# Cross-attention block followed by a low-rank GELU feed-forward block

A Trainium2 kernel in raw Bass, and a series of changes to it. Each change is traced through the code, then its result is given.

The kernel normalises 4096 rows of `x`, runs 16-head cross-attention over 77 context rows with a clamped softmax, stores the sum with the residual in `y_dram`, and then runs a normalised low-rank GELU feed-forward on it. The first phase walks `NA` = 16 blocks of 256 rows through `pairs(NA, body)`, and the second walks `NB` = 8 blocks of 512 rows through `body2`; work on neighbouring blocks overlaps. SyncE issues most of the loads and stores, TensorE the matmuls and transposes into the PSUM banks, ScalarE most of the high float32r halves, `Exp` and GELU, VectorE most of the low halves, statistics and reductions, and GpSimd further elementwise steps. Most products run as three passes over high and low halves listed in `PASSES`. Order between engines is written by hand as a semaphore increment and a `wait_ge` on a count that is either fixed or computed from the block and tile number.

## The inputs

The reference program's inputs, by name, type and shape:

~~~text
x: float32 [2, 2048, 512]
ctx_768: float32 [2, 77, 384]
L0_xattn_Wq: float32 [512, 512]
L0_xattn_bq: float32 [512]
L0_xattn_Wk: float32 [384, 512]
L0_xattn_bk: float32 [512]
L0_xattn_Wv: float32 [384, 512]
L0_xattn_bv: float32 [512]
L0_xattn_Wo: float32 [512, 512]
L0_xattn_bo: float32 [512]
L0_ffn_U1: float32 [512, 128]
L0_ffn_V1: float32 [128, 2048]
L0_ffn_b1: float32 [2048]
L0_ffn_U2: float32 [2048, 128]
L0_ffn_V2: float32 [128, 512]
L0_ffn_b2: float32 [512]
~~~

## The kernel

This version passes the check below. Parts that the changes do not touch are left out, as marked.

~~~python
import concourse.bass as bass
from concourse import mybir
from contextlib import ExitStack
F32 = mybir.dt.float32
F32R = mybir.dt.float32r
ALU = mybir.AluOpType
ACT = mybir.ActivationFunctionType
AX = mybir.AxisListType
P = 128
B, S, D = 2, 2048, 512
KV, CKV = 77, 384
H = 16
DH = D // H
GH = P // DH
G = H // GH
GW = GH * KV
HKV = H * KV
NCH = -(-HKV // P)
KD = D // P
KC = CKV // P
R, FF = 128, 2048
NFF = FF // P
EPS = 1e-5
CLAMP = 10000.0
SCALE = DH ** -0.5
PIECES = [(h, c) for h in range(H) for c in range(NCH) if c * P < (h + 1) * KV and (c + 1) * P > h * KV]
def head_at(q):
    return (q % G) * GH + q // G
NP = len(PIECES)
TA = 256
NA = B * S // TA
TPB = S // P
TB = 512
UB = TB // P
NB = B * S // TB
def num(j, b, d=0):
    return 2 * j + (b + d)
def there(total, j, b, d):
    return not isinstance(j, int) or 0 <= 2 * j + b + d < total
def shift(j, b, d):
    return j + (b + d) // 2, (b + d) % 2
def is_block(n, j, b):
    return isinstance(j, int) and 2 * j + b == n
def until(eng, sem, value):
    if not isinstance(value, int) or value > 0:
        eng.wait_ge(sem, value)
def pairs(total, body):
    for j in range(total // 2 + 1):
        body(j)
def xattn_ffn(nc, x, ctx, wq, bq, wk, bk, wv, bv, wo, bo, u1, v1, b1, u2, v2, b2, out):
    x_t = x.rearrange("b (t p) d -> (b t) p d", p=P)
    y_dram = nc.dram_tensor("y_between", [B * S, D], F32).ap()
# ... lines 53 to 56 left out
    with stack:
        def sb(name, shape, dt=F32):
            return stack.enter_context(nc.sbuf_tensor(name, shape, dt))
        def sem(name):
            return stack.enter_context(nc.semaphore(name))
# ... lines 62 to 122 left out
        bank = [stack.enter_context(nc.psum_tensor(f"bank{i}", [P, 512], F32)) for i in range(4, 8)]
        ps_s = stack.enter_context(nc.psum_tensor("ps_s", [P, 4, 512], F32))
# ... lines 125 to 162 left out
        PASSES = ((0, 0), (0, 1), (1, 0))
        def tile_row(j, b, u):
            return 2 * j + (b * TPB + u)
        def piece_rows(h, c):
            first, end = max(h * KV, c * P), min((h + 1) * KV, (c + 1) * P)
            return first - c * P, first - h * KV, end - first
        block = stack.enter_context(nc.Block())
        wq_half = lambda w, half: w[:, :, half * D // 2:(half + 1) * D // 2]
        TURNS, DOWNS = (4, 6, 8, 10), (5, 7, 9, 11)
        ADDS, STATS, NORMS = (1, 5, 9, 13), (5, 7, 9, 10), (12, 13, 14, 15)
        EARLY = 4
        def final(j, b, c):
            return is_block(NB - 1, j, b) and c == NFF - 1
        def early(j, b, c):
            return is_block(0, j, b) and c < EARLY
        @block.sync
        def _(sp):
            def held(value):
# ... lines 181 to 191 left out
            for half in range(2):
                sp.dma_start(wq_half(wq_f, half),
                             wq_half(wq.rearrange("(k p) n -> p k n", p=P), half)).then_inc(in_wq[half], 16)
            sp.dma_start(wv_f, wv.rearrange("(k p) n -> p k n", p=P)).then_inc(in_wv, 16)
            load_x(0, 1)
# ... lines 197 to 201 left out
            for q, (h, c) in enumerate(PIECES):
                p0, kv0, n = piece_rows(h, c)
                sp.dma_start(vrows[p0:p0 + n, :, q, :],
                             v_f[kv0:kv0 + n, :, head_at(h) * DH:(head_at(h) + 1) * DH]).then_inc(v_placed, 16)
                if q == NP // 2:
                    load_x(2, 0)
            def load_ffn():
                sp.wait_ge(k_full, 1)
                sp.dma_start(v1_f, v1).then_inc(in_ffn, 16)
                sp.dma_start(u2_f, u2.rearrange("(k p) n -> p k n", p=P)).then_inc(in_ffn, 16)
                sp.dma_start(u1_f, u1.rearrange("(k p) n -> p k n", p=P)).then_inc(in_ffn, 16)
                sp.dma_start(v2_f, v2).then_inc(in_ffn, 16)
            def load_y(j, b):
                until(sp, outs[b], 16 * UB * (j - 1))
                if is_block(2, j, b):
                    sp.wait_ge(ffn_lo[3], 1)
                sp.dma_start(y_of(j, b), y_b[j + b * (S // TB), :, :, :]).then_inc(in_y[b], 16)
            def body(j):
                for b in range(2):
                    if is_block(0, j, b):
                        sp.wait_ge(wo_lo, 1)
                    if is_block(3, j, b):
                        load_ffn()
                    if there(NA, j, b, 3) and not (is_block(0, j, b) or is_block(1, j, b)):
                        load_x(*shift(j, b, 3))
                    if is_block(NA - 2, j, b):
                        for k in range(2):
                            sp.wait_ge(y_out[k], 16 * (TB // TA))
                        sp.wait_ge(z_done, 2 * NA)
                        load_y(0, 0)
                    if is_block(NA, j, b):
                        for k in range(2, 4):
                            sp.wait_ge(y_out[k], 16 * (TB // TA))
                        sp.wait_ge(ffn_lo[1], 1)
                        load_y(0, 1)
                    if there(NA, j, b, -2):
                        for u in range(2):
                            k = 2 * b + u
                            row = held(tile_row(j - 1, b, u))
                            sp.wait_ge(y_done, 2 * num(j, b, -2) + u + 1)
                            sp.dma_start(y_t[row, :, :], xb[:, k, :]).then_inc(y_out[k], 16)
                    if there(NA, j, b, 0):
                        for u in range(2):
                            k = 2 * b + u
                            row = held(tile_row(j, b, u))
                            until(sp, y_out[k], 16 * j)
                            sp.dma_start(xb[:, k, :], x_t[row, :, :]).then_inc(in_xb[k], 16)
            pairs(NA, body)
            for k in range(4):
                sp.wait_ge(y_out[k], 16 * (NA // 2))
            def body2(j):
                for b in range(2):
                    if there(NB, j, b, 2):
                        load_y(j + 1, b)
                    if there(NB, j, b, -1):
                        jj, bb = shift(j, b, -1)
                        for t in range(UB):
                            row = UB * jj + (bb * TPB + t)
                            sp.wait_ge(o2_done, UB * num(j, b, -1) + t + 1)
                            sp.dma_start(out_t[row, :, :], y_of(jj, bb)[:, t, :])\
                              .then_inc(outs[bb], 16)
            for j in range(NB // 2 + 1):
                body2(j)
            for b in range(2):
                sp.wait_ge(outs[b], 16 * UB * (NB // 2))
        @block.gpsimd
        def _(pool):
# ... lines 269 to 274 left out
            def rstd_of(j, b):
# ... lines 276 to 278 left out
                pool.tensor_tensor(var_e[:, 2 * b:2 * b + 2], mv[:, 2 * b:2 * b + 2, 1], eps_c[:, 0:2],
                                   ALU.add).then_inc(var_done, 1)
                pool.wait_ge(var_done, n + 1)
                pool.tensor_tensor(rstd[:, 2 * b:2 * b + 2], var_e[:, 2 * b:2 * b + 2], mhalf[:, 0:2],
# ... lines 283 to 286 left out
            pool.tensor_tensor(wq_half(wq_r[:, 1, :, :], 1), wq_half(wq_f, 1),
                               wq_half(wq_r[:, 0, :, :], 1).bitcast(F32), ALU.subtract).then_inc(wq_lo_pool, 1)
            rstd_of(0, 1)
            pool.wait_ge(wo_hi, 1)
            pool.tensor_tensor(wo_r[:, 1, :, :], wo_f, wo_r[:, 0, :, :].bitcast(F32),
                               ALU.subtract).then_inc(wo_lo, 1)
            def heads(t, k):
                return t[:, k, 0:HKV].rearrange("p (h w) -> p h w", h=H)
            def subtract_max(j, b, u):
                k = 2 * b + u
                pool.wait_ge(s_max, 2 * num(j, b) + u + 1)
                pool.tensor_tensor(heads(sc, k), heads(sc, k),
                                   smax[:, k, :].unsqueeze(2).broadcast_to([P, H, KV]),
# ... lines 300 to 312 left out
            def rstd2_of(j, b):
                n = 2 * j + b
                pool.wait_ge(mv2, UB * (n + 1))
                until(pool, z2_done, UB * n)
                pool.tensor_tensor(var_b[:, :, 0], mv_b[:, :, 1], eps_c[:, :], ALU.add).then_inc(var2, 1)
                pool.wait_ge(var2, n + 1)
                pool.tensor_tensor(rstd_b[:, :, 0], var_b[:, :, 0], mhalf[:, :], ALU.pow).then_inc(rstd2, 1)
            def body(j):
                for b in range(2):
                    if there(NA, j, b, -1):
                        normalise(*shift(j, b, -1), 1)
                    if is_block(1, j, b):
                        rstd_of(1, 1)
                    if there(NA, j, b, 0):
                        subtract_max(j, b, 0)
                    if is_block(NA - 1, j, b):
                        rstd2_of(0, 0)
                    if there(NA, j, b, -1):
                        x_plus_bo(*shift(j, b, -1), 0)
                        x_plus_bo(*shift(j, b, -1), 1)
                    if is_block(0, j, b):
                        rstd_of(1, 0)
                        normalise(0, 0, 0)
                    if there(NA, j, b, 0):
                        subtract_max(j, b, 1)
                        if not is_block(0, j, b):
                            normalise(j, b, 0)
                    if there(NA, j, b, 3) and not is_block(0, j, b):
                        rstd_of(*shift(j, b, 3))
            pairs(NA, body)
            def y_plus_b2(j, b, t):
                if is_block(0, j, b) and t == 0:
                    pool.wait_ge(in_b2, 16)
                pool.wait_ge(z2_done, UB * (2 * j + b) + t + 1)
                y = y_of(j, b)[:, t, :]
                pool.tensor_tensor(y, y, bias_row[:, :], ALU.add).then_inc(yb_done, 1)
            rstd2_of(0, 1)
            def body2(j):
                for b in range(2):
                    for c in range(NFF):
                        if c % 2 and there(NB, j, b, 0) and not final(j, b, c):
                            pool.wait_ge(h_hi_odd, 8 * num(j, b) + c // 2 + 1)
                            pool.tensor_tensor(hs[:, c % 4, 1, :], hg[:, c % 4, :],
                                               hs[:, c % 4, 0, :].bitcast(F32), ALU.subtract)\
                                .then_inc(h_lo_odd, 1)
                        if c == 11 and there(NB, j, b, 2):
                            rstd2_of(j + 1, b)
                        if c in ADDS and there(NB, j, b, 0):
                            y_plus_b2(j, b, ADDS.index(c))
            for j in range(NB // 2 + 1):
                body2(j)
        @block.scalar
        def _(act):
            for row, v in ((0, bq), (G, bk), (2 * G, b1)):
                n = v.shape[0] // P
                act.dma_start(bias_f[row:row + n, :], v.rearrange("(g p) -> g p", p=P)).then_inc(in_bias, 16)
            act.dma_start(bias_row[:, :], bv.partition_broadcast(P)).then_inc(in_bv, 16)
            def turned_z(j, b):
                n = 2 * j + b
                for u in range(2):
                    bk_ = z_bank(j, b, u)
                    act.wait_ge(zt_full, 2 * n + u + 1)
                    act.activation(zt[:, 0, :, u * P:(u + 1) * P],
                                   bk_[:, :].rearrange("p (k t) -> p k t", k=KD), ACT.Copy).then_inc(zt_hi, 1)
            def q_copy(j, b, half):
                n = 2 * j + b
                act.wait_ge(q_full, 2 * n + half + 1)
                for i in range(2):
                    g = 2 * half + i
                    last = act.activation(qt[:, b, g, :], B4[:, i * TA:(i + 1) * TA], ACT.Identity,
                                          bias=bq_c[:, g:g + 1])
                last.then_inc(q_done, 1)
            for half in range(2):
                act.wait_ge(in_wq[half], 16)
                act.activation(wq_half(wq_r[:, 0, :, :], half), wq_half(wq_f, half), ACT.Copy).then_inc(wq_hi, 1)
                if half == 0:
                    turned_z(0, 0)
            act.wait_ge(bias_ready, 1)
            q_copy(0, 0, 0)
            act.wait_ge(in_wo, 16)
            act.activation(wo_r[:, 0, :, :], wo_f, ACT.Copy).then_inc(wo_hi, 1)
            q_copy(0, 0, 1)
            turned_z(0, 1)
            def copy_probs(j, b, u, parts):
                s = 2 * (2 * j + b) + u
                for part in parts:
                    c0, bk_ = 4 * part, (B5, B6, B5)[part]
                    nch = min(4, NCH - c0)
                    act.wait_ge(pt_full, 3 * s + (part + 1))
                    act.activation(pt[:, c0:c0 + nch, u * P:(u + 1) * P],
                                   bk_[:, 0:nch * P].rearrange("p (c t) -> p c t", c=nch),
                                   ACT.Copy).then_inc(pt_copied, 1)
            def exponent(j, b, u):
                k = 2 * b + u
                act.wait_ge(s_sub, 2 * num(j, b) + u + 1)
                act.activation(sc[:, k, 0:HKV], sc[:, k, 0:HKV], ACT.Exp).then_inc(s_exp, 1)
            def heads_high(j, b):
                n = 2 * j + b
                for half, bk_ in ((0, B5), (1, B6)):
                    act.wait_ge(pv_full, 2 * n + half + 1)
                    act.activation(ot[:, 0, 2 * half:2 * half + 2, :],
                                   bk_[:, :].rearrange("p (g t) -> p g t", g=2), ACT.Copy).then_inc(ot_hi, 1)
            def ffn_high(i):
                hi, src = ((u1_r[:, 0, :, :], u1_f), (v1_r[:, 0, :], v1_f), (v2_r[:, 0, :], v2_f),
                           (u2_r[:, 0, :, :], u2_f))[i]
                act.activation(hi, src, ACT.Copy).then_inc(ffn_hi[i], 1)
            def turned_z2(j, b, t):
                act.wait_ge(z2t_full, UB * (2 * j + b) + t + 1)
                act.activation(z2t[:, 0, :, t * P:(t + 1) * P],
                               z2_bank(j, b, t).rearrange("p (k t) -> p k t", k=KD),
                               ACT.Copy).then_inc(z2t_hi, 1)
            def p1_high(j, b):
                act.wait_ge(p1_full, 2 * j + b + 1)
                act.activation(p1t[:, b, 0, :], p1_bank(j, b)[:, :], ACT.Copy).then_inc(p1_hi, 1)
            def body(j):
                for b in range(2):
                    before, after = there(NA, j, b, -1), there(NA, j, b, 1)
                    for u in range(2):
                        if before:
                            copy_probs(*shift(j, b, -1), u, (0, 1))
                        if is_block(NA, j, b) and u == 0:
                            ffn_high(1)
                            p1_high(0, 0)
                        if after:
                            q_copy(*shift(j, b, 1), u)
                        if before:
                            copy_probs(*shift(j, b, -1), u, (2,))
                        if u == 0 and is_block(0, j, b):
                            act.wait_ge(v_copied, 2)
                            act.dma_start(bias_row[:, :], bo.partition_broadcast(P)).then_inc(in_bo, 16)
                        if u == 0 and there(NA, j, b, 0):
                            exponent(j, b, 0)
                    if there(NA, j, b, 2):
                        turned_z(j + 1, b)
                    if is_block(NA - 2, j, b):
                        act.wait_ge(q_full, 2 * NA)
                        act.wait_ge(in_ffn, 4 * 16)
                        ffn_high(0)
                        ffn_high(2)
                        ffn_high(3)
                    if is_block(NA - 1, j, b):
                        turned_z2(0, 0, 0)
                        turned_z2(0, 0, 1)
                    if there(NA, j, b, 0):
                        exponent(j, b, 1)
                    if is_block(NA, j, b):
# ... lines 459 to 470 left out
            def gelu(j, b, c):
                n = NFF * num(j, b) + c
                act.wait_ge(h_full, n + 1)
                if not isinstance(j, int) or n >= 4:
                    if c % 2:
                        act.wait_ge(h_lo_odd, 8 * num(j, b) + (c + 1) // 2 - 2)
                    else:
                        act.wait_ge(h_lo, 8 * num(j, b) + c // 2 - 1)
                act.activation(hg[:, c % 4, :], ps_s[:, c % 4, :], ACT.Gelu_apprx_tanh,
                               bias=b1_c[:, c:c + 1]).then_inc(h_gelu, 1)
            pairs(NA, body)
            def q2_high(j, b):
                act.wait_ge(u2_done, NFF * (2 * j + b + 1))
                act.activation(q2t[:, 0, :], (B4, B5)[b][:, :], ACT.Copy).then_inc(q2_hi, 1)
            def body2(j):
                for b in range(2):
                    for c in range(NFF):
                        if there(NB, j, b, 0):
                            n = NFF * num(j, b) + c
                            if not early(j, b, c):
                                gelu(j, b, c)
                            if c % 2:
                                if not isinstance(j, int) or n >= 4:
                                    act.wait_ge(u2_done, n - 3)
                                act.wait_ge(h_gelu, n + 1)
                                act.activation(hs[:, c % 4, 0, :], hg[:, c % 4, :], ACT.Copy)\
                                   .then_inc(h_hi_odd, 1)
                        if c == 3 and there(NB, j, b, -1):
                            q2_high(*shift(j, b, -1))
                        if c in TURNS and there(NB, j, b, 1):
                            turned_z2(*shift(j, b, 1), TURNS.index(c))
                        if c == 13 and there(NB, j, b, 1):
                            p1_high(*shift(j, b, 1))
# ... lines 504 to 506 left out
        def _(dve):
            def norm_stats(j, b, u):
                k = 2 * b + u
                n = 2 * (2 * j + b) + u
                dve.wait_ge(in_x[k], 16 * (j + 1))
                until(dve, z_done, n - 3)
                dve.bn_stats(stats[:, k, :], xa[:, k, :]).then_inc(stats_done, 1)
                dve.wait_ge(stats_done, n + 1)
                dve.memset(stall[:, :], 0.0)
                dve.bn_aggr(mv[:, k, :], stats[:, k, :]).then_inc(mv_done, 1)
            def norm_z(j, b):
                n = 2 * j + b
                dve.wait_ge(rstd_done, n + 1)
                for u in range(2):
                    k = 2 * b + u
                    until(dve, zt_full, 2 * n + u - 1)
                    dve.tensor_scalar(z[:, u, :], xa[:, k, :], mv[:, k, 0:1], rstd[:, k:k + 1],
                                      ALU.subtract, ALU.mult).then_inc(z_done, 1)
            def turned_z(j, b):
                n = 2 * j + b
                for u in range(2):
                    bk_ = z_bank(j, b, u)
                    dve.wait_ge(zt_hi, 2 * n + u + 1)
                    dve.tensor_tensor(zt[:, 1, :, u * P:(u + 1) * P],
                                      bk_[:, :].rearrange("p (k t) -> p k t", k=KD),
                                      zt[:, 0, :, u * P:(u + 1) * P].bitcast(F32),
                                      ALU.subtract).then_inc(zt_lo, 1)
            def v_sum(b):
                dve.wait_ge(v_full, b + 1)
                dve.tensor_tensor(v_f[:, b, :], (B5, B7)[b][0:KV, :], bias_row[0:KV, :],
                                  ALU.add).then_inc(v_copied, 1)
            dve.wait_ge(ctx_turned, 1)
            dve.tensor_copy(once[:, 0:KC * B * KV], B7[:, 0:KC * B * KV]).then_inc(ctx_copied, 1)
            dve.wait_ge(bias_turned, 1)
            dve.tensor_copy(bias_c[:, :], B5[:, 0:2 * G + NFF]).then_inc(bias_ready, 1)
            norm_stats(0, 0, 0)
            norm_stats(0, 0, 1)
            norm_z(0, 0)
            dve.wait_ge(wq_hi, 1)
            dve.tensor_tensor(wq_half(wq_r[:, 1, :, :], 0), wq_half(wq_f, 0),
                              wq_half(wq_r[:, 0, :, :], 0).bitcast(F32), ALU.subtract).then_inc(wq_lo, 1)
            turned_z(0, 0)
            dve.wait_ge(k_full, 1)
# ... lines 550 to 565 left out
            def clip(j, b, u):
# ... lines 567 to 569 left out
                dve.tensor_scalar(sc[:, k, 0:HKV].rearrange("p (g w) -> p g w", g=G), ps_s[:, :, 0:GW],
                                  CLAMP, -CLAMP, ALU.min, ALU.max).then_inc(s_clip, 1)
            def heads(k):
                return sc[:, k, 0:HKV].rearrange("p (h w) -> p h w", h=H)
            def maxima(j, b, u):
                k, s = 2 * b + u, 2 * (2 * j + b) + u
                dve.wait_ge(s_clip, s + 1)
                dve.tensor_reduce(smax[:, k, :], heads(k), AX.X, ALU.max).then_inc(s_max, 1)
            def sums(j, b, u):
                k, s = 2 * b + u, 2 * (2 * j + b) + u
                dve.wait_ge(s_exp, s + 1)
                dve.tensor_reduce(ssum[:, k, :], heads(k), AX.X, ALU.add).then_inc(s_sum, 1)
                dve.wait_ge(s_sum, s + 1)
                dve.reciprocal(rsum[:, k, :], ssum[:, k, :]).then_inc(s_rec, 1)
            def heads_low(j, b):
                n = 2 * j + b
                for half, bk_ in ((0, B5), (1, B6)):
                    dve.wait_ge(ot_hi, 2 * n + half + 1)
                    dve.tensor_tensor(ot[:, 1, 2 * half:2 * half + 2, :],
                                      bk_[:, :].rearrange("p (g t) -> p g t", g=2),
                                      ot[:, 0, 2 * half:2 * half + 2, :].bitcast(F32),
                                      ALU.subtract).then_inc(ot_lo, 1)
            def y_sum(j, b, u):
                k, s = 2 * b + u, 2 * (2 * j + b) + u
                dve.wait_ge(o_full, s + 1)
                dve.wait_ge(xb_done, s + 1)
                dve.tensor_tensor(xb[:, k, :], B7[:, :], xb[:, k, :], ALU.add).then_inc(y_done, 1)
            def ffn_low(i):
                dve.wait_ge(ffn_hi[i], 1)
                lo, src, hi = ((u1_r[:, 1, :, :], u1_f, u1_r[:, 0, :, :]), (v1_r[:, 1, :], v1_f, v1_r[:, 0, :]),
                               (v2_r[:, 1, :], v2_f, v2_r[:, 0, :]), (u2_r[:, 1, :, :], u2_f, u2_r[:, 0, :, :]))[i]
                dve.tensor_tensor(lo, src, hi.bitcast(F32), ALU.subtract).then_inc(ffn_lo[i], 1)
            def norm_stats2(j, b, t):
                n = UB * (2 * j + b) + t
                dve.wait_ge(in_y[b], 16 * (j + 1))
                dve.bn_stats(stats_b[:, t, :], y_of(j, b)[:, t, :]).then_inc(stats2, 1)
                dve.wait_ge(stats2, n + 1)
                dve.memset(stall[:, :], 0.0)
                dve.bn_aggr(mv_b[:, t, :], stats_b[:, t, :]).then_inc(mv2, 1)
            def norm_z2(j, b, t):
# ... lines 610 to 612 left out
                dve.tensor_scalar(z2[:, t, :], y_of(j, b)[:, t, :], mv_b[:, t, 0:1], rstd_b[:, t, :],
                                  ALU.subtract, ALU.mult).then_inc(z2_done, 1)
            def turned_z2(j, b, t):
                dve.wait_ge(z2t_hi, UB * (2 * j + b) + t + 1)
                dve.tensor_tensor(z2t[:, 1, :, t * P:(t + 1) * P],
                                  z2_bank(j, b, t).rearrange("p (k t) -> p k t", k=KD),
                                  z2t[:, 0, :, t * P:(t + 1) * P].bitcast(F32),
                                  ALU.subtract).then_inc(z2t_lo, 1)
            def p1_low(j, b):
                dve.wait_ge(p1_hi, 2 * j + b + 1)
                dve.tensor_tensor(p1t[:, b, 1, :], p1_bank(j, b)[:, :], p1t[:, b, 0, :].bitcast(F32),
                                  ALU.subtract).then_inc(p1_lo, 1)
            def h_split(j, b, c):
                n = NFF * num(j, b) + c
                dve.wait_ge(h_gelu, n + 1)
                if not isinstance(j, int) or n >= 4:
                    dve.wait_ge(u2_done, n - 3)
                dve.tensor_copy(hs[:, c % 4, 0, :], hg[:, c % 4, :]).then_inc(h_hi, 1)
                dve.wait_ge(h_hi, 8 * num(j, b) + c // 2 + 1)
                dve.tensor_tensor(hs[:, c % 4, 1, :], hg[:, c % 4, :],
                                  hs[:, c % 4, 0, :].bitcast(F32), ALU.subtract).then_inc(h_lo, 1)
            def first_blocks():
                clip(0, 0, 0)
# ... lines 636 to 657 left out
            def body(j):
# ... lines 659 to 661 left out
                for b in range(2):
                    here, before = there(NA, j, b, 0), there(NA, j, b, -1)
                    for u in range(2):
# ... lines 665 to 673 left out
                                norm_z2(0, 0, t)
                        if u == 1 and here:
                            sums(j, b, 0)
                        if u == 0 and there(NA, j, b, 2):
                            norm_z(j + 1, b)
                        if is_block(NA, j, b) and u == 0:
                            ffn_low(1)
                            p1_low(0, 0)
                            ffn_low(2)
                        if there(NA, j, b, -2):
                            y_sum(j - 1, b, u)
                        if is_block(NA, j, b) and u == 0:
                            ffn_low(3)
                        if is_block(NA + 1, j, b) and u == 0:
                            h_split(0, 0, 2)
                        if is_block(NA - 2, j, b):
                            norm_stats2(0, 0, u)
                        if there(NA, j, b, 3):
                            norm_stats(*shift(j, b, 3), u)
                    if there(NA, j, b, 2):
                        turned_z(j + 1, b)
                    if is_block(NA - 1, j, b):
                        turned_z2(0, 0, 0)
                        turned_z2(0, 0, 1)
                    if here and not is_block(NA - 1, j, b):
                        sums(j, b, 1)
                    if is_block(NA, j, b):
                        norm_stats2(0, 1, 0)
# ... lines 702 to 708 left out
                    if is_block(NA, j, b):
                        norm_stats2(0, 1, 2)
                        norm_stats2(0, 1, 3)
                        h_split(0, 0, 0)
            pairs(NA, body)
            def q2_low(j, b):
                dve.wait_ge(q2_hi, 2 * j + b + 1)
                dve.tensor_tensor(q2t[:, 1, :], (B4, B5)[b][:, :], q2t[:, 0, :].bitcast(F32),
                                  ALU.subtract).then_inc(q2_lo, 1)
            def out_sum(j, b, t):
                n = UB * (2 * j + b) + t
                dve.wait_ge(o2_full, n + 1)
                dve.wait_ge(yb_done, n + 1)
                y = y_of(j, b)[:, t, :]
                dve.tensor_tensor(y, o2_bank(j, b, t), y, ALU.add).then_inc(o2_done, 1)
            for t in range(UB):
                norm_z2(0, 1, t)
            def body2(j):
                for b in range(2):
                    for c in range(NFF):
                        if there(NB, j, b, 0):
                            if c % 2 == 0 and not early(j, b, c):
                                h_split(j, b, c)
                        if there(NB, j, b, 0) and final(j, b, c):
                            dve.wait_ge(h_hi_odd, 8 * NB)
                            dve.tensor_tensor(hs[:, c % 4, 1, :], hg[:, c % 4, :],
                                              hs[:, c % 4, 0, :].bitcast(F32), ALU.subtract)\
                               .then_inc(h_lo_last, 1)
                        if c == 3 and there(NB, j, b, -1):
                            q2_low(*shift(j, b, -1))
                        if c in TURNS and there(NB, j, b, 1):
                            turned_z2(*shift(j, b, 1), TURNS.index(c))
                        if c in DOWNS and there(NB, j, b, -1):
                            out_sum(*shift(j, b, -1), DOWNS.index(c))
                        if c in STATS and there(NB, j, b, 2):
                            norm_stats2(j + 1, b, STATS.index(c))
                        if c in NORMS and there(NB, j, b, 2):
                            norm_z2(j + 1, b, NORMS.index(c))
                        if c == 13 and there(NB, j, b, 1):
                            p1_low(*shift(j, b, 1))
# ... lines 749 to 751 left out
        def _(pe):
            def product(ps, lhs, rhs, first=True, last=True):
                for i, (a, c) in enumerate(PASSES):
                    mm = pe.matmul(ps, lhs(a), rhs(c), start=first and i == 0,
                                   stop=last and i == len(PASSES) - 1)
                return mm
            def turn_z(j, b):
                n = 2 * j + b
                for u in range(2):
                    bk_ = z_bank(j, b, u)
                    pe.wait_ge(z_done, 2 * n + u + 1)
                    if u == 0:
                        if isinstance(j, int) and n < 3:
                            until(pe, zt_lo, 2 * n - 1)
                        else:
                            pe.wait_ge(pt_copied, 6 * n - 13)
                    elif is_block(2, j, b):
                        pe.wait_ge(v_copied, 2)
                    elif is_block(3, j, b):
                        pe.wait_ge(zt_lo, 2 * n)
                    else:
                        until(pe, q_done, 2 * n)
                    for k in range(KD):
                        last = pe.transpose(bk_[:, k * P:(k + 1) * P], z[:, u, k * P:(k + 1) * P],
                                            ident[:, :])
                    last.then_inc(zt_full, 1)
            def project_q(j, b, half):
                n = 2 * j + b
                pe.wait_ge(zt_lo, 2 * n + 2)
                if half:
                    pe.wait_ge(q_done, 2 * n + 1)
                elif is_block(2, j, b) or is_block(3, j, b):
                    pe.wait_ge(q_done, 2 * n)
                for i in range(2):
                    g = 2 * half + i
                    for k in range(KD):
                        last = product(B4[:, i * TA:(i + 1) * TA],
                                       lambda a: wq_r[:, a, k, g * P:(g + 1) * P],
                                       lambda a: zt[:, a, k, :], k == 0, k == KD - 1)
                last.then_inc(q_full, 1)
# ... lines 792 to 796 left out
                    for i in range(GH):
                        rows = slice(i * DH, (i + 1) * DH)
                        last = pe.matmul(ps_s[:, i, g * KV:(g + 1) * KV], qt[rows, b, g, u * P:(u + 1) * P],
                                         kt[rows, g, b, :])
                last.then_inc(s_full, 1)
            def turn_probs(j, b, u, parts):
                k, n = 2 * b + u, 2 * j + b
                s = 2 * n + u
                for part in parts:
                    bk_ = (B5, B6, B5)[part]
                    if part == 0:
                        pe.wait_ge(s_norm, s + 1)
                        if u == 0 and isinstance(j, int) and n == 0:
                            pe.wait_ge(v_copied, 1)
                        elif u == 0:
                            pe.wait_ge(ot_lo, 2 * n - 1)
                        else:
                            pe.wait_ge(pt_copied, 3 * s)
                    elif part == 1 and u == 0:
                        if isinstance(j, int) and n == 0:
                            pe.wait_ge(zt_lo, 5)
                        else:
                            pe.wait_ge(ot_lo, 2 * n)
                    elif part == 2:
                        pe.wait_ge(pt_copied, 3 * s + 1)
                    for c in range(4 * part, min(4 * part + 4, NCH)):
                        last = pe.transpose(bk_[:, (c % 4) * P:(c % 4 + 1) * P],
                                            sc[:, k, c * P:(c + 1) * P], ident[:, :])
                    last.then_inc(pt_full, 1)
# ... lines 826 to 831 left out
            def weigh_values(j, b):
                n = 2 * j + b
                pe.wait_ge(pt_copied, 6 * n + 6)
                for half, bk_ in ((0, B5), (1, B6)):
                    if half and (not isinstance(j, int) or n + 3 < NA):
                        pe.wait_ge(zt_lo, 2 * (n + 3) + 1)
                    for i in range(2):
                        for head, q, c, first, final in value_steps(2 * half + i):
                            d0 = head * DH
                            last = pe.matmul(bk_[d0:d0 + DH, i * TA:(i + 1) * TA], vrows[:, b, q, :],
                                             pt[:, c, :], start=first, stop=final)
                    last.then_inc(pv_full, 1)
            def project_out(j, b, u):
                n = 2 * j + b
                pe.wait_ge(ot_lo, 2 * n + 2)
                until(pe, y_done, 2 * n + u)
                for k in range(KD):
                    last = product(B7[:, :], lambda a: ot[:, a, k, u * P:(u + 1) * P],
                                   lambda a: wo_r[:, a, k, :], k == 0, k == KD - 1)
                last.then_inc(o_full, 1)
            def turn_z2(j, b, t):
                n = 2 * j + b
                pe.wait_ge(z2_done, UB * n + t + 1)
                if is_block(0, j, b):
                    until(pe, z2t_lo, t - 1)
                elif t == 0:
                    until(pe, p1_lo, n)
                else:
                    pe.wait_ge(z2t_lo, UB * n + t)
                for k in range(KD):
                    last = pe.transpose(z2_bank(j, b, t)[:, k * P:(k + 1) * P], z2[:, t, k * P:(k + 1) * P],
                                        ident[:, :])
                last.then_inc(z2t_full, 1)
# ... lines 865 to 910 left out
            def hidden(j, b, c):
                n = 2 * j + b
                if c == 0:
                    pe.wait_ge(p1_lo, n + 1)
                if not isinstance(j, int) or NFF * n + c >= 4:
                    pe.wait_ge(h_gelu, NFF * n + c - 3)
                product(ps_s[:, c % 4, :], lambda a: v1_r[:, a, c * P:(c + 1) * P],
                        lambda a: p1t[:, b, a, :]).then_inc(h_full, 1)
            def project_u2(j, b, c):
                n = 2 * j + b
                if final(j, b, c):
                    pe.wait_ge(h_lo_last, 1)
                elif c % 2:
                    pe.wait_ge(h_lo_odd, 8 * n + (c + 1) // 2)
                else:
                    pe.wait_ge(h_lo, 8 * n + c // 2 + 1)
                if c == 0:
                    until(pe, q2_lo, n - 1)
                product((B4, B5)[b][:, :], lambda a: u2_r[:, a, c, :], lambda a: hs[:, c % 4, a, :],
                        c == 0, c == NFF - 1).then_inc(u2_done, 1)
            def body(j):
                for b in range(2):
                    here, before, after = there(NA, j, b, 0), there(NA, j, b, -1), there(NA, j, b, 1)
                    for u in range(2):
# ... lines 935 to 940 left out
                        if is_block(NA, j, b) and u == 0:
                            pe.wait_ge(ffn_lo[0], 1)
                            project_u1(0, 0)
                        if is_block(NA, j, b) and u == 1:
                            hidden(0, 0, 1)
                        if after:
                            project_q(*shift(j, b, 1), u)
                        if before:
                            turn_probs(*shift(j, b, -1), u, (2,))
                        if there(NA, j, b, -2):
                            if isinstance(j, int) and num(j, b, -2) == 0 and u == 0:
                                pe.wait_ge(wo_lo, 1)
                                pe.wait_ge(zt_lo, 8)
                            project_out(j - 1, b, u)
                        if is_block(NA, j, b) and u == 0:
                            pe.wait_ge(ffn_lo[1], 1)
                            hidden(0, 0, 0)
                        if is_block(NA + 1, j, b) and u == 0:
                            pe.wait_ge(ffn_lo[3], 1)
                            project_u2(0, 0, 0)
                    if there(NA, j, b, 2):
                        turn_z(j + 1, b)
                    if is_block(NA - 1, j, b):
                        pe.wait_ge(s_clip, 2 * NA)
                        turn_z2(0, 0, 0)
                        turn_z2(0, 0, 1)
                    if before:
                        if is_block(1, j, b):
                            pe.wait_ge(v_placed, 16 * NP)
                        weigh_values(*shift(j, b, -1))
                    if is_block(NA - 1, j, b):
                        turn_z2(0, 0, 2)
                        turn_z2(0, 0, 3)
                    if is_block(NA, j, b):
                        hidden(0, 0, 2)
                        hidden(0, 0, 3)
            pairs(NA, body)
            def project_v2(j, b, t):
                n = 2 * j + b
                pe.wait_ge(q2_lo, n + 1)
                if is_block(0, j, b) and t == 0:
                    pe.wait_ge(ffn_lo[2], 1)
                    pe.wait_ge(y_done, 2 * NA)
                if not is_block(NB - 1, j, b) or t == 0:
                    until(pe, o2_done, UB * n + t)
                product(o2_bank(j, b, t), lambda a: q2t[:, a, t * P:(t + 1) * P],
                        lambda a: v2_r[:, a, :]).then_inc(o2_full, 1)
            def body2(j):
                for b in range(2):
                    for c in range(NFF):
                        if there(NB, j, b, 0) and not early(j, b, c):
                            hidden(j, b, c)
                        if c >= 3 and there(NB, j, b, 0) and not (is_block(0, j, b) and c == 3):
                            project_u2(j, b, c - 3)
                        if c < 3 and there(NB, j, b, -1):
                            project_u2(*shift(j, b, -1), NFF + c - 3)
                        if c in TURNS and there(NB, j, b, 1):
                            turn_z2(*shift(j, b, 1), TURNS.index(c))
                        if c in DOWNS and there(NB, j, b, -1):
                            project_v2(*shift(j, b, -1), DOWNS.index(c))
                        if c == 12 and there(NB, j, b, 1):
                            project_u1(*shift(j, b, 1))
            for j in range(NB // 2 + 1):
                body2(j)
_NAMES = ["x", "ctx_768", "L0_xattn_Wq", "L0_xattn_bq", "L0_xattn_Wk", "L0_xattn_bk", "L0_xattn_Wv",
          "L0_xattn_bv", "L0_xattn_Wo", "L0_xattn_bo", "L0_ffn_U1", "L0_ffn_V1", "L0_ffn_b1",
          "L0_ffn_U2", "L0_ffn_V2", "L0_ffn_b2"]
def kernel(**inputs):
# ... lines 1009 to 1013 left out
    for name in _NAMES:
        a = np.ascontiguousarray(inputs[name])
        arrays[f"in_{name}"] = a
        args.append(nc.dram_tensor(f"in_{name}", a.shape, mybir.dt.from_np(a.dtype), kind="ExternalInput").ap())
    out = nc.dram_tensor("out", inputs["x"].shape, F32, kind="ExternalOutput").ap()
# ... lines 1019 to 1022 left out
~~~

## The check

Each version is built for the chip and then run in the instruction-level simulator with its race detector on. The run must end, and the outputs must be finite and agree with the reference within bounds. A version can fail by a data race (a PSUM bank conflict among them), a semaphore race, a deadlock, NaN or inf, wrong values, a read of memory that it has not written, or a refusal by the build. The simulator fills memory that was never written with NaN and refuses most reads of bytes that still belong to an earlier tile.

## Change 1, to the kernel above

This one passes the check and is taken as given; some later changes start from it.

~~~diff
--- before.py
+++ after.py
@@ -170,6 +170,7 @@
         wq_half = lambda w, half: w[:, :, half * D // 2:(half + 1) * D // 2]
         TURNS, DOWNS = (4, 6, 8, 10), (5, 7, 9, 11)
         ADDS, STATS, NORMS = (1, 5, 9, 13), (5, 7, 9, 10), (12, 13, 14, 15)
+        LAST_ADDS = (1, 3, 5, 9)
         EARLY = 4
         def final(j, b, c):
             return is_block(NB - 1, j, b) and c == NFF - 1
@@ -213,8 +214,6 @@
                 sp.dma_start(v2_f, v2).then_inc(in_ffn, 16)
             def load_y(j, b):
                 until(sp, outs[b], 16 * UB * (j - 1))
-                if is_block(2, j, b):
-                    sp.wait_ge(ffn_lo[3], 1)
                 sp.dma_start(y_of(j, b), y_b[j + b * (S // TB), :, :, :]).then_inc(in_y[b], 16)
             def body(j):
                 for b in range(2):
@@ -229,11 +228,16 @@
                             sp.wait_ge(y_out[k], 16 * (TB // TA))
                         sp.wait_ge(z_done, 2 * NA)
                         load_y(0, 0)
-                    if is_block(NA, j, b):
+                    if is_block(NA - 1, j, b):
                         for k in range(2, 4):
                             sp.wait_ge(y_out[k], 16 * (TB // TA))
                         sp.wait_ge(ffn_lo[1], 1)
                         load_y(0, 1)
+                    if is_block(NA, j, b):
+                        for k in range(2):
+                            sp.wait_ge(y_out[k], 2 * 16 * (TB // TA))
+                        sp.wait_ge(ffn_lo[3], 1)
+                        load_y(1, 0)
                     if there(NA, j, b, -2):
                         for u in range(2):
                             k = 2 * b + u
@@ -251,7 +255,7 @@
                 sp.wait_ge(y_out[k], 16 * (NA // 2))
             def body2(j):
                 for b in range(2):
-                    if there(NB, j, b, 2):
+                    if there(NB, j, b, 2) and not is_block(0, j, b):
                         load_y(j + 1, b)
                     if there(NB, j, b, -1):
                         jj, bb = shift(j, b, -1)
@@ -357,8 +361,9 @@
                                 .then_inc(h_lo_odd, 1)
                         if c == 11 and there(NB, j, b, 2):
                             rstd2_of(j + 1, b)
-                        if c in ADDS and there(NB, j, b, 0):
-                            y_plus_b2(j, b, ADDS.index(c))
+                        adds = LAST_ADDS if is_block(NB - 1, j, b) else ADDS
+                        if c in adds and there(NB, j, b, 0):
+                            y_plus_b2(j, b, adds.index(c))
             for j in range(NB // 2 + 1):
                 body2(j)
         @block.scalar
@@ -431,7 +436,6 @@
                         if before:
                             copy_probs(*shift(j, b, -1), u, (0, 1))
                         if is_block(NA, j, b) and u == 0:
-                            ffn_high(1)
                             p1_high(0, 0)
                         if after:
                             q_copy(*shift(j, b, 1), u)
@@ -444,12 +448,14 @@
                             exponent(j, b, 0)
                     if there(NA, j, b, 2):
                         turned_z(j + 1, b)
+                    if is_block(NA - 4, j, b):
+                        act.wait_ge(in_ffn, 4 * 16)
+                        ffn_high(3)
+                        ffn_high(1)
                     if is_block(NA - 2, j, b):
                         act.wait_ge(q_full, 2 * NA)
-                        act.wait_ge(in_ffn, 4 * 16)
                         ffn_high(0)
                         ffn_high(2)
-                        ffn_high(3)
                     if is_block(NA - 1, j, b):
                         turned_z2(0, 0, 0)
                         turned_z2(0, 0, 1)
@@ -677,15 +683,16 @@
                         if u == 0 and there(NA, j, b, 2):
                             norm_z(j + 1, b)
                         if is_block(NA, j, b) and u == 0:
-                            ffn_low(1)
                             p1_low(0, 0)
                             ffn_low(2)
                         if there(NA, j, b, -2):
                             y_sum(j - 1, b, u)
-                        if is_block(NA, j, b) and u == 0:
-                            ffn_low(3)
                         if is_block(NA + 1, j, b) and u == 0:
                             h_split(0, 0, 2)
+                        if is_block(NA - 3, j, b) and u == 0:
+                            ffn_low(3)
+                        if is_block(NA - 2, j, b) and u == 0:
+                            ffn_low(1)
                         if is_block(NA - 2, j, b):
                             norm_stats2(0, 0, u)
                         if there(NA, j, b, 3):
~~~

## Change 2, on top of change 1

~~~diff
--- before.py
+++ after.py
@@ -172,6 +172,8 @@
         ADDS, STATS, NORMS = (1, 5, 9, 13), (5, 7, 9, 10), (12, 13, 14, 15)
         LAST_ADDS = (1, 3, 5, 9)
         EARLY = 4
+        def q2_parts(j, b):
+            return [slice(0, TA), slice(TA, TB)] if is_block(NB - 1, j, b) else [slice(0, TB)]
         def final(j, b, c):
             return is_block(NB - 1, j, b) and c == NFF - 1
         def early(j, b, c):
@@ -487,7 +489,8 @@
             pairs(NA, body)
             def q2_high(j, b):
                 act.wait_ge(u2_done, NFF * (2 * j + b + 1))
-                act.activation(q2t[:, 0, :], (B4, B5)[b][:, :], ACT.Copy).then_inc(q2_hi, 1)
+                for cols in q2_parts(j, b):
+                    act.activation(q2t[:, 0, cols], (B4, B5)[b][:, cols], ACT.Copy).then_inc(q2_hi, 1)
             def body2(j):
                 for b in range(2):
                     for c in range(NFF):
@@ -719,9 +722,10 @@
                         h_split(0, 0, 0)
             pairs(NA, body)
             def q2_low(j, b):
-                dve.wait_ge(q2_hi, 2 * j + b + 1)
-                dve.tensor_tensor(q2t[:, 1, :], (B4, B5)[b][:, :], q2t[:, 0, :].bitcast(F32),
-                                  ALU.subtract).then_inc(q2_lo, 1)
+                for i, cols in enumerate(q2_parts(j, b)):
+                    dve.wait_ge(q2_hi, 2 * j + b + i + 1)
+                    dve.tensor_tensor(q2t[:, 1, cols], (B4, B5)[b][:, cols], q2t[:, 0, cols].bitcast(F32),
+                                      ALU.subtract).then_inc(q2_lo, 1)
             def out_sum(j, b, t):
                 n = UB * (2 * j + b) + t
                 dve.wait_ge(o2_full, n + 1)
@@ -926,8 +930,14 @@
             def project_u2(j, b, c):
                 n = 2 * j + b
                 if final(j, b, c):
+                    pe.wait_ge(h_hi_odd, 8 * NB)
+                    for a in range(2):
+                        pe.matmul((B4, B5)[b][:, :], u2_r[:, a, c, :], hs[:, c % 4, 0, :], start=False, stop=False)
                     pe.wait_ge(h_lo_last, 1)
-                elif c % 2:
+                    pe.matmul((B4, B5)[b][:, :], u2_r[:, 0, c, :], hs[:, c % 4, 1, :], start=False, stop=True)\
+                      .then_inc(u2_done, 1)
+                    return
+                if c % 2:
                     pe.wait_ge(h_lo_odd, 8 * n + (c + 1) // 2)
                 else:
                     pe.wait_ge(h_lo, 8 * n + c // 2 + 1)
@@ -984,7 +994,7 @@
             pairs(NA, body)
             def project_v2(j, b, t):
                 n = 2 * j + b
-                pe.wait_ge(q2_lo, n + 1)
+                pe.wait_ge(q2_lo, n + 1 + (1 if is_block(NB - 1, j, b) and t >= 2 else 0))
                 if is_block(0, j, b) and t == 0:
                     pe.wait_ge(ffn_lo[2], 1)
                     pe.wait_ge(y_done, 2 * NA)
~~~

The change splits the last block's `q2_high` and `q2_low` into two column parts, and has its last `project_u2` issue two matmuls before waiting on `h_lo_last`. Two things are to be checked: whether the parts never let ScalarE and VectorE access the `(B4, B5)[b]` bank at once, and whether the `q2_hi` and `q2_lo` counts cover the columns that each `q2_low` part and `project_v2` reads.

In the last block n is 7, so `(B4, B5)[b]` is B5, a single 2 KiB bank, and `q2_parts` returns columns 0:256 and 256:512. `q2_high` waits once, on `u2_done`, and then issues both copies. The first raises `q2_hi` from 7 to 8, the second raises it to 9. `q2_low` waits for `2 * j + b + i + 1`, which is 8 for part 0.

At 8 VectorE may start reading B5 columns 0:256 while ScalarE goes on to its copy of B5 columns 256:512. No wait stands between these two reads, and both span all 128 partitions. The Trainium skill's PSUM page states that two engines on one bank and quadrant at once collide, two reads on disjoint columns included, and that colliding readers mostly get wrong data. Separate columns therefore protect nothing.

The counts themselves fit. `q2_lo` reaches 8 and then 9; tiles 0 and 1 of `project_v2` read columns 0:256 behind 8, and tiles 2 and 3 read the rest behind 9. The unordered bank access in B5 is the data race.

Verdict: it fails with a data race.

Result: the version failed with a data race.

~~~text
PsumBankConflict: PSUM bank conflict (core 0): DVE READ(bank5) and the earlier Activation READ(bank5) both use PSUM bank 1, partitions 0-31, and nothing orders them: the earlier instruction is Activation instruction #510 and engine DVE is only synchronized with Activation instructions through #509. Two engines may not access one 2048-byte PSUM bank within the same 32-partition quadrant at the same time, reads included and whether or not their bytes overlap (here partitions 0-127 on Activation and 0-127 on DVE): the bank is one single-ported RAM per partition and the hardware does not arbitrate. On trn2 the NEFF runs to completion and NRT reports TRAINIUM_NC_ERROR_TYPE_PSUM_COLLISION (NRT_EXEC_COMPLETED_WITH_ERR, code 1004), a colliding read can return corrupted data and a colliding Activation or DVE write is mostly dropped; measured for every pairing of a PE write, an Activation read or write and a DVE read or write in one block, clean across quadrants and across banks. Order the two with a semaphore wait, or put them on different banks. (neuron-cc's scheduler fences such pairs, in a pass concourse does not run; Tile serializes the accesses to each PSUM bank.)
[cut]
~~~

## Change 3, to the kernel above

~~~diff
--- before.py
+++ after.py
@@ -574,20 +574,20 @@
             def maxima(j, b, u):
                 k, s = 2 * b + u, 2 * (2 * j + b) + u
                 dve.wait_ge(s_clip, s + 1)
-                dve.tensor_reduce(smax[:, k, :], heads(k), AX.X, ALU.max).then_inc(s_max, 1)
+                dve.tensor_reduce(smax[:, k, :], heads(u), AX.X, ALU.max).then_inc(s_max, 1)
             def sums(j, b, u):
                 k, s = 2 * b + u, 2 * (2 * j + b) + u
                 dve.wait_ge(s_exp, s + 1)
-                dve.tensor_reduce(ssum[:, k, :], heads(k), AX.X, ALU.add).then_inc(s_sum, 1)
+                dve.tensor_reduce(ssum[:, k, :], heads(u), AX.X, ALU.add).then_inc(s_sum, 1)
                 dve.wait_ge(s_sum, s + 1)
                 dve.reciprocal(rsum[:, k, :], ssum[:, k, :]).then_inc(s_rec, 1)
             def heads_low(j, b):
                 n = 2 * j + b
                 for half, bk_ in ((0, B5), (1, B6)):
                     dve.wait_ge(ot_hi, 2 * n + half + 1)
-                    dve.tensor_tensor(ot[:, 1, 2 * half:2 * half + 2, :],
-                                      bk_[:, :].rearrange("p (g t) -> p g t", g=2),
-                                      ot[:, 0, 2 * half:2 * half + 2, :].bitcast(F32),
+                    dve.tensor_tensor(ot[:, 1, half::2, :],
+                                      bk_[:, :].rearrange("p (e t) -> p e t", e=2),
+                                      ot[:, 0, half::2, :].bitcast(F32),
                                       ALU.subtract).then_inc(ot_lo, 1)
             def y_sum(j, b, u):
                 k, s = 2 * b + u, 2 * (2 * j + b) + u
~~~

The change makes `maxima` and `sums` reduce over `heads(u)` instead of `heads(k)`, and makes `heads_low` address `ot` by `half::2` instead of by adjacent pairs. Two things are to be checked: whether `heads(u)` names the slot of `sc` that `clip` and `exponent` wrote for that tile, and whether `half::2` selects the groups of `ot` that `heads_high` copied from the same bank.

`exponent` works on `sc[:, k, 0:HKV]` with k = `2 * b + u`, and `heads(k)` is that slot. For b = 0 the numbers u and k agree. For b = 1 the slot is 2 + u, but `heads(u)` reads slot 0 or 1, so `smax[:, k, :]` and `ssum[:, k, :]` receive values of another tile. The first place does not hold.

`heads_high` copies B5 into groups 0 and 1 of `ot[:, 0]` and raises `ot_hi` to 2n + 1, then copies B6 into groups 2 and 3 and raises it to 2n + 2. `heads_low` with half = 0 waits for 2n + 1 and then reads `ot[:, 0, half::2, :]`, which is groups 0 and 2. Group 2 belongs to the second copy. In block 0 VectorE passes at `ot_hi` = 1 while ScalarE may still be writing group 2: a data race on `ot`. The operands would mismatch too, since B5 holds groups 0 and 1.

A wrong sum is judged only when outputs are compared after the run has ended; the race detector objects at this read in block 0.

Verdict: it fails with a data race.

Result: the version failed with a data race.

~~~text
RaceCondition: Single-core race (core 0)
READ(ot_r) without proper synchronization with prior op WRITE(ot_r) which is Activation instruction #40, but this READ is only synchronized with Activation instructions through #39.
Prior Instruction I-951 : ACT Activation wait:S[pv_full]>=2 out=[dt.float32r@ot_r_set+512:[[2048, 128], [1, 512]]] in=[dt.float32@bank6_set:[[512, 128], [1, 512]], 0, 1, 0] func=ActivationFunctionType.Copy  update:S[ot_hi]++1
Current Instruction I-2194 : DVE TensorTensor wait:S[ot_hi]>=1 out=[dt.float32r@ot_r_set+1024:[[2048, 128], [512, 2], [1, 256]]] in=[dt.float32@bank5_set:[[512, 128], [1, 512]], dt.float32@ot_r_set:[[2048, 128], [512, 2], [1, 256]]] op=AluOpType.subtract  update:S[ot_lo]++1
~~~

## Change 4, on top of change 1

~~~diff
--- before.py
+++ after.py
@@ -926,8 +926,14 @@
             def project_u2(j, b, c):
                 n = 2 * j + b
                 if final(j, b, c):
+                    pe.wait_ge(h_hi_odd, 8 * NB)
+                    for a in range(2):
+                        pe.matmul((B4, B5)[b][:, :], u2_r[:, a, c, :], hs[:, c % 4, 0, :], start=False, stop=False)
                     pe.wait_ge(h_lo_last, 1)
-                elif c % 2:
+                    pe.matmul((B4, B5)[b][:, :], u2_r[:, 0, c, :], hs[:, c % 4, 1, :], start=False, stop=True)\
+                      .then_inc(u2_done, 1)
+                    return
+                if c % 2:
                     pe.wait_ge(h_lo_odd, 8 * n + (c + 1) // 2)
                 else:
                     pe.wait_ge(h_lo, 8 * n + c // 2 + 1)
@@ -988,10 +994,20 @@
                 if is_block(0, j, b) and t == 0:
                     pe.wait_ge(ffn_lo[2], 1)
                     pe.wait_ge(y_done, 2 * NA)
-                if not is_block(NB - 1, j, b) or t == 0:
-                    until(pe, o2_done, UB * n + t)
+                until(pe, o2_done, UB * n + t)
                 product(o2_bank(j, b, t), lambda a: q2t[:, a, t * P:(t + 1) * P],
                         lambda a: v2_r[:, a, :]).then_inc(o2_full, 1)
+            def project_last_v2(j, b):
+                pe.wait_ge(q2_hi, NB)
+                pe.wait_ge(o2_done, UB * (NB - 1))
+                for t in range(UB):
+                    for i in range(2):
+                        pe.matmul(o2_bank(j, b, t), q2t[:, 0, t * P:(t + 1) * P], v2_r[:, i, :],
+                                  start=i == 0, stop=False)
+                pe.wait_ge(q2_lo, NB)
+                for t in range(UB):
+                    pe.matmul(o2_bank(j, b, t), q2t[:, 1, t * P:(t + 1) * P], v2_r[:, 0, :],
+                              start=False, stop=True).then_inc(o2_full, 1)
             def body2(j):
                 for b in range(2):
                     for c in range(NFF):
~~~

The change splits the last `project_u2` around its `h_lo_last` wait, makes `project_v2` wait on `o2_done` for every tile, and defines `project_last_v2`. Two things are to be checked: whether the three separate matmuls add the same products as `product` and read each half of `hs` after its write, and whether each last-block `o2_done` wait is met by an `out_sum` independent of that `project_v2`.

`PASSES` is ((0, 0), (0, 1), (1, 0)). For c = 15 `product` added high `u2_r` by high `hs`, high by low, and low by high, with start false because c is not 0. The loop over `a` now issues `u2_r[:, 0]` and `u2_r[:, 1]` against `hs[:, 3, 0, :]`, and then `u2_r[:, 0]` meets `hs[:, 3, 1, :]`: the same products, all with `start=False`. ScalarE raises `h_hi_odd` eight times per block, so `8 * NB` = 64 is the final high half; `h_lo_last` guards the low half. `u2_done` rises once, on the third matmul. The Trainium skill's TensorE page states that matmuls complete in program order, so 128 still means the whole sum.

`out_sum` raises `o2_done` once per tile. For n = 7 the waits are 28 to 31. Block 6's last `out_sum` meets 28. Each later t is met by `out_sum` of t - 1, which needs `project_v2` of t - 1, already issued, and `yb_done` from GpSimd's block 7. None needs tile t itself.

`project_last_v2` is a new name that no changed line calls, so it issues nothing.

Verdict: it passes the check.

Result: the version passed the check.
